# A change to a kernel

A Trainium2 kernel in raw Bass. Each change is traced through the code before it is run; then its result is given, and at the end why.

## The inputs

From the reference program:

~~~python
kernel_name = 'mk_gps_d1_gnn_r8_59c911'
~~~

The reference program's inputs, by name, type and shape:

~~~text
x: float32 [1250, 768]
src: int32 [21250]
dst: int32 [21250]
L0_gnn_norm_g: float32 [768]
L0_gnn_norm_b: float32 [768]
L0_gnn_W1: float32 [768, 768]
L0_gnn_a_src1: float32 [4, 192]
L0_gnn_a_dst1: float32 [4, 192]
L0_gnn_b1: float32 [768]
L0_gnn_W2: float32 [768, 192]
L0_gnn_a_src2: float32 [2, 96]
L0_gnn_a_dst2: float32 [2, 96]
L0_gnn_b2: float32 [192]
L0_gnn_Wu: float32 [960, 768]
L0_gnn_bu: float32 [768]
L0_mix_kqv_w: float32 [2304, 768]
L0_mix_kqv_b: float32 [2304]
L0_mix_proj_w: float32 [768, 768]
L0_mix_proj_b: float32 [768]
L0_mix_w: float32 [12, 32, 64]
L0_ffn_router_w: float32 [8, 768]
L0_ffn_w1: float32 [8, 256, 768]
L0_ffn_w2: float32 [8, 768, 256]
~~~

## The kernel

This version passes the check below. Parts that the changes do not touch are left out, as marked.

~~~python
import math
from contextlib import ExitStack
import concourse.bass as bass
from concourse import mybir
P = 128
def gps_layer(nc, x, src, dst, norm_g, norm_b, W1, a_src1, a_dst1, b1, W2, a_src2, a_dst2, b2, Wu, bu,
              kqvT, kq_b, v_b, projT, proj_b, mix_w, routerT, w1T, w2T, out):
    F32, F32R, BF16 = mybir.dt.float32, mybir.dt.float32r, mybir.dt.bfloat16
    I32, U32, U16, U8 = mybir.dt.int32, mybir.dt.uint32, mybir.dt.uint16, mybir.dt.uint8
    ALU, ACT, AX = mybir.AluOpType, mybir.ActivationFunctionType, mybir.AxisListType
    N, D = x.shape
    NT = -(-N // P)
    T = NT * P
    LAST = N - (NT - 1) * P
    KD = D // P
    HALF = D // 2
    H1, C1 = a_src1.shape
    H2, C2 = a_src2.shape
    MH, HD, M = mix_w.shape
    E, _, FI = w1T.shape
    GR = src.shape[1]
# ... lines 22 to 25 left out
    TAB = T * T
# ... lines 27 to 41 left out
    with ctx:
        def sb(name, shape, dt=F32):
            return ctx.enter_context(nc.sbuf_tensor("sb_" + name, shape, dt))
        ident, ones = sb("ident", [P, P]), sb("ones", [P, P])
        BW = (2 * KW - 1) * P
        before = sb("before", [P, BW])
# ... lines 48 to 51 left out
        rs1, rs2 = sb("rs1", [P, NT]), sb("rs2", [P, NT])
# ... lines 53 to 67 left out
        scol, a02 = sb("scol", [P, 2 * H1, NT]), sb("a02", [P, H1, NT])
# ... lines 69 to 83 left out
        def at(name, off, shape, dt=F32):
            return nc.alloc_sbuf_tensor_at(name, shape, dt, offset=BASE + off)
        EARLY = 178560
# ... lines 87 to 95 left out
        junk_m = before[:, :].bitcast(BF16)
        wa, wag = (at(n, EARLY + 2688 + 576 * i, [P, KD, NS]) for i, n in enumerate(("wa", "wag")))
        wag_hi, wag_lo = (at(n, EARLY + 3840 + 576 * i, [P, KD, NS], F32R) for i, n in enumerate(("wag_hi", "wag_lo")))
        xnT = (at("xnT_hi", 0, [P, KD, T], F32R), at("xnT_lo", 30720, [P, KD, T], F32R))
        xrow = at("xrow", 61440, [P, NT, D])
        kp = at("kp", 92480, [P, NT, MH * M])
        qpT = at("qpT", 92480, [P, 3, T])
        qn_lo = at("qn_lo", 92480, [P, 3, T], F32R)
# ... lines 104 to 107 left out
        qn_hi = [at("qn_hi0", 61440, [P, T], F32R), at("qn_hi1", 66560, [P, T], F32R)]
        W6 = KD * HALF * 4
        SL = [107840 + i * 2 * W6 for i in range(3)]
# ... lines 111 to 113 left out
        TAIL = SL[2] + 2 * W6
        kq = [[at(f"kq{i}{j}", TAIL + 4096 * i + 2048 * j, [P, 512]) for j in range(2)] for i in range(2)]
        whole = [at(f"whole{i}", SL[i], [P, KD, D]) for i in range(3)]
        KR, UR = 2, 5
# ... lines 118 to 120 left out
        qn_hi.append(at("qn_hi2", KEYS, [P, T], F32R))
        Dp = [at(f"Dp{i}", (71680, KEYS + 5120)[i], [P, 512]) for i in range(2)]
        ubuf = [at(f"ubuf{i}", TAIL + 1536 * i, [P, HALF]) for i in range(UR)]
        h1 = at("h1", 61440, [P, NT, H1, S1])
        cnt = [at(f"cnt{i}", SL[0] + 512 + 2560 * i if i < 7 else EARLY + 2560 * (i - 7), [P, T], U16) for i in range(NT)]
        ident_b = junk_d[:, 0:P]
        a_row = [at(f"a_row{h}", (98080, 103200, 92960, TAIL)[h], [P, T]) for h in range(H1)]
# ... lines 128 to 135 left out
        pen = [at(f"pen{i}", TAIL + 5120 + 2560 * i if i < 4 else SL[2] + 2560 * (i - 4), [P, T], BF16) for i in range(NT)]
        u1_row = [at(f"u1_row{h}", 98080 if h == 0 else 10240 * (h - 1), [P, T]) for h in range(H1)]
        u2_row = [at(f"u2_row{h}", 103200 if h == 0 else 10240 * h - 5120, [P, T]) for h in range(H1)]
        RING = 40960
        vbuf = [at(f"vbuf{i}", RING + 5120 * i, [P, T]) for i in range(2)]
        pbuf = [at(f"pbuf{i}", RING + 10240 + 5120 * i if i < 2 else 92960, [P, T]) for i in range(3)]
        ahead = at("ahead", 0, [P, KD, T])
# ... lines 143 to 152 stand in the diff
        wuoT = [at(f"wuoT{k}", (104320, 7680)[k], [P, KD, C2]) for k in range(2)]
        x1T = [at(f"x1T{i}", o, [P, 3, P]) for i, o in enumerate((104320, 105856, 38912))]
# ... lines 155 to 157 left out
        a2_row = [at(f"a2_row{h}", 5120 * h, [P, T]) for h in range(H2)]
        u1_row_b = [at(f"u1_row_b{h}", 10240 + 5120 * h, [P, T]) for h in range(H2)]
        u2_row_b = [at(f"u2_row_b{h}", 20480 + 5120 * h, [P, T]) for h in range(H2)]
        o2 = at("o2", 0, [P, NT, H2 * C2])
        x1 = at("x1", 61440, [P, NT, D])
        o2T = [[at(f"o2T{i}{j}", 7680 + 1024 * (2 * i + j), [C2, 2, P], F32R) for j in range(2)] for i in range(2)]
        junk_y = at("junk_y", 105472, [P, D], BF16)
        yrow = [at(f"yrow{i}", 108544 + 3072 * i, [P, D]) for i in range(4)]
        f1_all, f2_all = at("f1_all", 132512, [P, E, KD, FI]), at("f2_all", 12288, [P, E, 2, D])
        NP_ = (2 * N + E * (P - 1)) // P
# ... lines 168 to 172 left out
        lrow = at("lrow", TAIL, [EM, T])
# ... lines 174 to 178 left out
        def small(name, shape, dt=F32):
            size = 4 if dt != BF16 else 2
            here = spare[0]
            spare[0] += -(-math.prod(shape[1:]) * size // 32) * 32
            return at(name, here, shape, dt)
# ... lines 184 to 193 left out
        owner = small("owner", [P, NP_], I32)
        dm, dv, du = (small(n, [P, E]) for n in ("dm", "dv", "du"))
# ... lines 196 to 201 stand in the diff
        orow = [at(f"orow{i}", 61440 + 3072 * i, [P, D]) for i in range(3)]
        bank = [ctx.enter_context(nc.psum_tensor(f"bank{i}", [P, 512], F32)) for i in range(8)]
        def dram(name, shape, dt=F32):
            return nc.dram_tensor(name, shape, dt).ap()
        table = [dram(f"table{i}", (TAB + UNUSED, 1), U16) for i in range(2)]
        table_rows = [t[0:TAB, :].rearrange("(s d) o -> s (d o)", d=T) for t in table]
        key_d = dram("key_d", (GR, P))
        acc_d = dram("acc_d", (T, D))
        s_d, m_d = dram("s_d", (2 * H1 * NT, P)), dram("m_d", (H1 * 2 * NT, P))
        v_d, b1w2_d = dram("v_d", (D, D)), dram("b1w2_d", (1, WX))
        y_d = dram("y_d", (T, D))
        def row_of(d, k):
            return d.rearrange("(k t) p -> k (t p)", t=NT)[k:k + 1, :].broadcast_to([P, T])
        def sem(name):
            return ctx.enter_context(nc.semaphore(name))
# ... lines 217 to 241 left out
        ident_done, cnt_diag = sem("ident_done"), sem("cnt_diag")
        u_in = [sem(f"u_in{i}") for i in range(UR)]
        u_out = [sem(f"u_out{i}") for i in range(UR)]
        dots_done, s_out = sem("dots_done"), sem("s_out")
        a_in = [sem(f"a_in{i}") for i in range(H1)]
        cnt_in = [sem(f"cnt_in{i}") for i in range(NT)]
# ... lines 248 to 251 left out
        leak_done, z_done, e_done, p_done, p_used = (sem(n) for n in ("leak_done", "z_done", "e_done", "p_done", "p_used"))
        g_in, g_hi_done, g_split = sem("g_in"), sem("g_hi_done"), sem("g_split")
        rw_sum_done = sem("rw_sum_done")
# ... lines 255 to 261 stand in the diff
        soft_exp, prob_done, chosen_done = sem("soft_exp"), sem("prob_done"), sem("chosen_done")
        marks_done = sem("marks_done")
# ... lines 264 to 280 left out
        def reserve_fold(of_v, of_t):
            if of_v is not None:
                reserve("V", of_v, 0), reserve("V", of_v, 1)
            if of_t is not None:
                reserve("wT", of_t, 0), reserve("wT", of_t, 1)
        for j, name in enumerate(K_MAIN):
            reserve("k", *name)
            for t in SPAN_AT.get(j, ()):
# ... lines 289 to 308 left out
        for j, (c, m) in enumerate(Q_MAIN):
            reserve("q", c, m)
            if j and Q_MAIN[j - 1][1] % 2 == 0:
# ... lines 312 to 318 stand in the diff
            for t in range(NT):
# ... lines 320 to 331 left out
        for hf in range(2):
            for t in range(NT):
                reserve("h1", hf, t)
                for dt in PEN_AT.get((hf, t), ()):
# ... lines 336 to 342 left out
                reserve("agg", h, i)
# ... lines 344 to 350 stand in the diff
                    reserve("uR2", k, h, c)
        for t in range(NT + 1):
# ... lines 353 to 356 left out
            if t == SPREAD_AT:
# ... lines 358 to 370 left out
        reserve("pos"), reserve("list"), reserve("imp")
# ... lines 372 to 433 left out
        def _(sp):
            sp.dma_start(src_c[:, :], src).then_inc(edges_in, 16)
            sp.dma_start(dst_c[:, :], dst).then_inc(edges_in, 16)
            def load_weights(i):
# ... lines 438 to 441 left out
                if h is None:
# ... lines 443 to 476 left out
            def layer_weights(f, s):
                k, r0, r1 = SLOT_ROWS[s]
                of_rows = slice((3 * f + k) * P + r0, (3 * f + k) * P + r1)
                sp.dma_start(w2x[r0:r1, f, s, 0:C1], W2[of_rows, :]).then_inc(w2x_in, 16)
                for j, v in enumerate((a_src1, a_dst1)):
                    flat = v.rearrange("h c -> (h c)").rearrange("(c o) -> c o", o=1)
                    sp.dma_start(w2x[r0:r1, f, s, C1 + j:C1 + j + 1], flat[of_rows, :],
# ... lines 484 to 493 stand in the diff
                        sp.dma_start(gb_c[:, j, :], v.rearrange("o (k p) -> p (o k)", p=P),
# ... lines 495 to 510 left out
            for i in range(2 * NT + 3):
                hf, t = divmod(i, NT)
                if i < 2 * NT:
                    if i >= UR:
                        sp.wait_ge(u_out[i % UR], 16 * (i // UR))
                    sp.dma_start(ubuf[i % UR][0:rows(t), :],
                                 x[t * P:t * P + rows(t), hf * HALF:(hf + 1) * HALF]).then_inc(u_in[i % UR], 16)
                if i >= 3:
                    k = i - 3
                    hf, t = divmod(k, NT)
                    evacuated(sp, "u", hf, t)
                    sp.dma_start(acc_d[t * P:(t + 1) * P, hf * HALF:(hf + 1) * HALF],
# ... lines 523 to 531 stand in the diff
            sp.dma_start(row_b[:, 0:WX], b1w2_d.broadcast_to([P, WX])).then_inc(rows_in, 16)
            def shift_rows_out(h):
# ... lines 534 to 541 left out
            for t in range(NT):
                sp.dma_start(x1[:, t, :], acc_d[t * P:(t + 1) * P, :]).then_inc(x_in[t], 16)
# ... lines 544 to 554 left out
            for t in range(NT):
                evacuated(sp, "fin", t, 0), evacuated(sp, "fin", t, 1)
# ... lines 557 to 563 stand in the diff
        @block.gpsimd
        def _(pool):
            nc.gpsimd.memset(zero[:, :], 0).then_inc(zero_done, 1)
            nc.gpsimd.memset(first[:, :], OFFSET).then_inc(zero_done, 1)
            for m, v in ((ident, 0.0), (ones, 1.0), (wk, 0.0), (wq, 0.0), (negk, 0.0), (negq, 0.0)):
# ... lines 569 to 572 left out
            nc.gpsimd.affine_select(out=ident[:, :], in_=ident[:, :], compare_op=ALU.not_equal, fill=1.0, base=0,
# ... lines 574 to 579 left out
            for half in range(2):
                r, c = slice(HD * half, HD * (half + 1)), M * half
# ... lines 582 to 591 left out
            for i, tab in enumerate(table):
                blank = (first, zero)[i]
                view = tab.rearrange("(p a n) o -> p a (n o)", p=P, n=ZW)
                pool.dma_start(view, blank[:, :].unsqueeze(1).broadcast_to([P, view.shape[1], ZW])).then_inc(table_zeroed[i], 16)
# ... lines 596 to 611 left out
            for i in range(NT):
                r = slice(i * P, (i + 1) * P)
                pool.dma_start(cnt[i][:, :], table_rows[0][r, :]).then_inc(cnt_in[i], 16)
            for i in range(NT):
                r = slice(i * P, (i + 1) * P)
                pool.wait_ge(cnt_in[i], 16)
                pool.dma_start(cnt[i][:, :], table_rows[1][r, :], accum_op=ALU.add).then_inc(cnt_in[i], 16)
# ... lines 619 to 627 left out
            pool.wait_ge(p_used, AHEAD)
# ... lines 629 to 640 left out
            nc.gpsimd.memset(tri[:, :], 1.0).then_inc(tables_done, 1)
            pool.wait_ge(tables_done, 8)
# ... lines 643 to 650 stand in the diff
                pool.indirect_dma_start(ygot[a % 3][:, :], None, y_d, bass.IndirectOffsetOnAxis(ap=fetch[:, a:a + 1], axis=0),
                                        bounds_check=T - 1).then_inc(got[a % 3], 16)
            half_rows = out.rearrange("n (h c) -> (n h) c", h=2)
            def send_rows(a, hf):
# ... lines 655 to 660 left out
                pool.indirect_dma_start(half_rows, bass.IndirectOffsetOnAxis(ap=send[:, hf, a:a + 1], axis=0),
                                        orow[a % 3][:, hf * HALF:(hf + 1) * HALF], None,
                                        compute_op=ALU.add, bounds_check=2 * N - 1).then_inc(added_out[hf], 16)
# ... lines 664 to 685 left out
        def split_gain_hi(act, i):
            loaded(act, i)
            for k in range(KD):
                ins = nc.scalar.activation(w_hi[SLOT[i]][:, k, :], w_raw[SLOT[i]][:, k, :], ACT.Copy, scale=gb_c[:, 0, k:k + 1])
# ... lines 690 to 703 left out
        def _(act):
            steps = [0]
            def step(ins):
                steps[0] += 1
                ins.then_inc(act_step, 1)
                act.wait_ge(act_step, steps[0])
# ... lines 710 to 712 left out
            def root(n, tiles=slice(0, NT)):
# ... lines 714 to 719 left out
            root(1, slice(0, 4))
            split_half_hi(act, K0)
            x_high(SPANS[0])
            root(2, slice(4, 8))
            act.wait_ge(k_consts_in, 16 * K_CONST)
            act.wait_ge(bias_done, 4)
            def channels(j, name, col, w):
                b = finished(act, *name)
                step(nc.scalar.activation(kq[j % 2][0][:, 0:w], b[:, 0:w], ACT.Identity, bias=kqb_c[:, col:col + 1]))
                nc.scalar.activation(kq[j % 2][1][:, 0:w], kq[j % 2][0][:, 0:w], ACT.Square).then_inc(free(*name), 1)
            def k_features(hf, c, m):
# ... lines 731 to 733 left out
                nc.scalar.activation(kp[:, s // P:s // P + n, 64 * m:64 * (m + 1)],
                                     b[:, 0:64 * n].rearrange("p (t f) -> p t f", t=n), ACT.Exp,
                                     bias=lfs[:, 0:1]).then_inc(free("kf", hf, c, m), 1)
# ... lines 737 to 754 left out
            for j, (hf, c, m) in enumerate(K_MAIN):
                if j == 2:
                    root(3, slice(8, NT))
# ... lines 758 to 760 left out
                x_high(SPAN_AT.get(j, ()))
# ... lines 762 to 765 left out
                of_v, of_t = FOLD_AT.get(j, (None, None))
                if of_v is not None:
                    v_rows(of_v)
                if of_t is not None:
# ... lines 770 to 780 left out
            step(nc.scalar.activation(KVbd[:, :, :], ones[:, :].unsqueeze(1).broadcast_to([P, KD, P]), ACT.Copy, scale=0.0))
            def mixing_blocks():
                b = finished(act, "kvt")
                pairs = b[:, 0:MH * M].rearrange("p (k f) -> p k f", k=KD)
                for q in range(2):
                    for a in range(2):
                        r, f = slice(HD * a, HD * (a + 1)), M * a
# ... lines 788 to 792 left out
                for a in range(4):
                    r = slice(M * a, M * (a + 1))
                    ins = nc.scalar.activation(KD_[r, :, r], sums[r, :, r], ACT.Copy)
                    ins.then_inc(free("ksT"), 1) if a == 3 else step(ins)
            def q_features(c, g):
                s, w = CHUNKS[c]
                b = finished(act, "qf", c, g)
                nc.scalar.activation(qpT[:, g, s:s + w], b[:, 0:w], ACT.Exp, bias=lfs[:, 0:1]).then_inc(free("qf", c, g), 1)
            def d_out(g, c):
# ... lines 802 to 808 left out
                nc.scalar.activation(Dp[i % 2][:, 0:w], b[:, 0:w], ACT.Identity, bias=eps_c[:, 0:1]).then_inc(free("D", g, c), 1)
# ... lines 810 to 813 left out
            for j, (c, m) in enumerate(Q_MAIN):
# ... lines 815 to 834 left out
                for g, d_c in {11: ((0, 0), (1, 0)), 12: ((2, 0),), 15: ((0, 1), (1, 1)), 16: ((2, 1),)}.get(j, ()):
                    d_out(g, d_c)
                for g, d_c in {13: ((0, 0),), 14: ((1, 0), (2, 0)), 17: ((0, 1),)}.get(j, ()):
# ... lines 838 to 845 left out
            def weight_rows(hf):
                s = slice(hf * HALF, (hf + 1) * HALF)
# ... lines 848 to 850 left out
            def h1_out(hf, t):
                b = finished(act, "h1", hf, t)
                heads = h1[:, t, 2 * hf:2 * hf + 2, 0:SO].rearrange("p h (e c) -> p h e c", e=H2)
                nc.scalar.activation(heads[:, :, :, 0:C2], b[:, 0:HALF].rearrange("p (h e c) -> p h e c", h=2, e=H2),
                                     ACT.Copy, scale=rs2[:, t:t + 1]).then_inc(free("h1", hf, t), 1)
            def mask(dt, j):
                b = finished(act, "pen", dt, j)
                nc.scalar.activation(pen[dt][:, 640 * j:640 * (j + 1)], b.bitcast(U16)[:, 0:640], ACT.Relu, scale=-BIG,
                                     bias=big[:, 0:1]).then_inc(free("pen", dt, j), 1)
            def attention_steps(h0, u2_r, row_ready):
                def leak(i):
                    g = h0 * NT + i
                    h, st = i // NT, i % NT
                    if st == 0:
# ... lines 865 to 871 stand in the diff
                    nc.scalar.activation(weights_of(g), weights_of(g), ACT.Exp).then_inc(e_done, 1)
# ... lines 873 to 886 left out
            for hf in range(2):
                for t in range(NT):
                    h1_out(hf, t)
                    for dt in PEN_AT.get((hf, t), ()):
                        if dt == 4:
                            finished(act, "h1", 0, NT - 1)
                        if dt == 0:
                            for i in range(UR):
                                act.wait_ge(u_out[i], 16 * (2 * NT // UR))
# ... lines 896 to 905 left out
                    for i in LESS_AT.get((hf, t), ()):
                        nc.scalar.activation(cnt[i][:, :], cnt[i][:, :], ACT.Identity, bias=less_c[:, 0:1]).then_inc(cnt_done, 1)
# ... lines 908 to 911 left out
            def attention(begun, h0, heads, leak, weights, between):
                for i in range(heads * NT):
                    if begun <= i + 1 < heads * NT:
                        leak(i + 1)
                    if i > 0 or not h0 == 0:
                        weights(i)
                    between(i)
            def sums_out(i):
                of_head = {NT + 1: (0, 1), NT + 3: (2, 3), NT + 4: (4,)}
                if i in of_head:
                    for k in of_head[i]:
# ... lines 923 to 925 left out
                        for d in range(2):
                            ins = nc.scalar.activation(h2_rows[:, 2 * k + d, :], pv[:, d, 0:SO], ACT.Copy, scale=rec[:, 2 * k + d:2 * k + d + 1])
                        ins.then_inc(free("agg", 0, k), 1)
            attention(AHEAD, 0, H1, first_leak, first_exp, sums_out)
            for h in range(H2):
                rows_out("aR", (), h, a2_row[h])
            for t in range(NT + 1):
# ... lines 933 to 942 left out
                if t == SPREAD_AT:
# ... lines 944 to 946 left out
                if t in (SPREAD_AT + 2, SPREAD_AT + 3):
                    second_leak(t - SPREAD_AT - 2)
# ... lines 949 to 972 left out
            def squares(t):
# ... lines 974 to 976 left out
                nc.scalar.activation(junk_y[:, :], x1[:, t, :], ACT.Square, bias=lgs[:, t, E:E + 1],
# ... lines 978 to 986 stand in the diff
                    if t >= 2:
# ... lines 988 to 991 left out
                    for k in range(H2):
                        ins = nc.scalar.activation(o2T[t % 2][0][:, k, :], b[0:C2, k * P:(k + 1) * P], ACT.Identity, bias=b2c[:, k:k + 1])
# ... lines 994 to 1003 stand in the diff
            nc.scalar.activation(warm[:, 0:1], eps_c[:, :], ACT.Exp)
# ... lines 1005 to 1024 left out
        def _(dve):
            steps = [0]
            def step(ins):
                steps[0] += 1
                ins.then_inc(dve_step, 1)
                dve.wait_ge(dve_step, steps[0])
# ... lines 1031 to 1034 left out
            def inv_std_begin(mvt, tiles=slice(0, NT)):
                roots[0] += 1
                nc.vector.tensor_scalar(nt1[:, tiles], mvt[:, tiles, 1], EPS, None, ALU.add).then_inc(var_done, 1)
            def inv_std_end(rs, tiles=slice(0, NT)):
# ... lines 1039 to 1044 left out
            def inv_std(mvt, rs, tiles=slice(0, NT)):
                inv_std_begin(mvt, tiles)
                inv_std_end(rs, tiles)
            def rs2_ready():
                nc.vector.tensor_copy(a02[:, 0, :], rs2[:, :]).then_inc(rs2_done, 1)
# ... lines 1050 to 1063 left out
            nc.vector.scalar_tensor_tensor(out=key[:, :], in0=src_c[:, :], scalar=float(T), in1=dst_c[:, :],
# ... lines 1065 to 1075 left out
            def x_lo(tiles):
                for t in tiles:
                    for h in range(2):
                        s = (slice(None), slice(3 * h, 3 * h + 3), slice(t * P, (t + 1) * P))
# ... lines 1080 to 1083 left out
            for tiles in SPANS:
# ... lines 1085 to 1087 left out
                inv_std(mv, rs1, slice(tiles[0], tiles[-1] + 1))
# ... lines 1089 to 1091 left out
                if tiles[0] == 0:
                    dve.wait_ge(w_hi_done, 1)
                    first_block_lo(slice(0, P)).then_inc(block_split, 1)
                x_lo(tiles)
                if tiles[0] == 0:
                    first_block_lo(slice(P, HALF)).then_inc(w_split, 1)
            def compare_chunk(c):
# ... lines 1099 to 1108 left out
                s = slice(c * KC, (c + 1) * KC)
# ... lines 1110 to 1115 left out
            for c in range(NCH):
# ... lines 1117 to 1121 left out
                    step(nc.vector.tensor_tensor(mv2[:, :, 1], mv2[:, :, 1], rs1[:, :], ALU.mult))
                    inv_std_begin(mv2)
# ... lines 1124 to 1138 stand in the diff
                        ins = nc.vector.tensor_reduce(out=w2_slots[:, :, C1 + 2 + 2 * e + j], in_=w2_prod[:, :, :], op=ALU.add, axis=AX.X)
                        ins.then_inc(w2x_done, 1)
# ... lines 1141 to 1148 left out
            for g in range(3):
                for hf in range(2):
                    i, s = 2 * g + hf, slice(hf * HALF, (hf + 1) * HALF)
# ... lines 1152 to 1168 left out
            def u_out_tile(hf, t):
                i = hf * NT + t
                u = ubuf[i % UR][:, :]
                dve.wait_ge(u_in[i % UR], 16 * (i // UR + 1))
# ... lines 1173 to 1175 left out
            def score_columns():
# ... lines 1177 to 1179 left out
                step(nc.vector.tensor_tensor(s_all, sums, rs2[:, :].unsqueeze(2).broadcast_to([P, NT, NS]), ALU.mult))
                step(nc.vector.tensor_reduce(out=run[:, 0:2 * H2], op=ALU.add, axis=AX.X,
                                             in_=b[:, NS * NT + E:NS * (NT + 1)].rearrange("p (j h) -> p j h", h=H1)))
                nc.vector.tensor_tensor(scol[:, :, :].rearrange("p j t -> p t j"), s_all[:, :, 0:E], of_b,
                                        ALU.add).then_inc(free("dot"), 1)
                evacuated(dve, "dot")
                nc.vector.tensor_scalar(a02[:, :, :], scol[:, 0:H1, :], SLOPE, None, ALU.mult).then_inc(dots_done, 1)
            for hf in range(2):
                for t in range(NT):
# ... lines 1189 to 1194 left out
                                                ALU.subtract).then_inc(wag_done, 1)
                    if (hf, t) == (0, 6):
# ... lines 1197 to 1224 stand in the diff
                mx, mc = mxc[:, h:h + n, :], mcol[:, h:h + n, :]
                step(nc.vector.tensor_tensor(mx, mx, scol[:, heads + h:heads + h + n, :], ALU.add))
                step(nc.vector.scalar_tensor_tensor(out=mc, in0=mx, scalar=SLOPE, in1=mx, op0=ALU.mult, op1=ALU.max))
                sc = scol[:, heads + h:heads + h + n, :]
# ... lines 1229 to 1238 stand in the diff
                evacuated(dve, "wb", 0), evacuated(dve, "wb", 1)
                step(nc.vector.tensor_tensor(row_t[:, 0:HALF], row_t[:, 0:HALF], row_t[:, HALF:D], ALU.add))
# ... lines 1241 to 1258 left out
            def head_maxima(h, tiles):
                for dt in tiles:
                    evacuated(dve, "pen", dt, 0), evacuated(dve, "pen", dt, 1)
                    masked_max(pen[dt], a_row, (h,), dt)
# ... lines 1263 to 1289 left out
            def attention(h0, heads, row_ready, u1_r, stride, chans, out_rows, added, stage, nbank, per, between):
                seq = [(h, st) for h in range(heads) for st in range(NT)]
                def slot_read(i):
                    h, st = seq[i]
                    if st == NT - 1:
                        finished(dve, stage, h, nbank - 1)
                    else:
                        dve.wait_ge(p_used, (h0 + h) * (NT - 1) + st + 1)
                def scores(i):
                    h, st = seq[i]
                    g = h0 * NT + i
                    if i >= 3:
                        slot_read(i - 3)
# ... lines 1303 to 1309 stand in the diff
                    pv = b[:, 0:per * stride].rearrange("p (d c) -> p d c", d=per)
                    of_bank = slice(per * i, per * (i + 1))
# ... lines 1312 to 1329 left out
                out_at = {1: range(soon), 2: range(soon, (soon + nbank + 1) // 2), 3: range((soon + nbank + 1) // 2, nbank)}
                scores(0)
                between(-1)
                for i in range(len(seq)):
                    h, st = seq[i]
                    early = h > 0 and st == 1 or (h0 == 0 and i == 0)
                    if i + 1 < len(seq) and not early:
# ... lines 1337 to 1347 stand in the diff
                    for k in range(nbank):
# ... lines 1349 to 1360 left out
            for k in range(5):
                b = finished(dve, "agg", H1 - 1, k)
                step(nc.vector.reciprocal(rec[:, 2 * k:2 * k + 2], b[:, 0:2 * S1].rearrange("p (d c) -> p d c", d=2)[:, :, SO]))
                last_head(k, slice(C2, S2), False)
            of_scores = bias2.rearrange("p (e c) -> p e c", e=H2)[:, :, C2:S2].rearrange("p e j -> p j e")
            step(nc.vector.tensor_tensor(scol[:, 0:2 * H2, :].rearrange("p (j e) t -> p j e t", e=H2),
                                         h2[:, :, :, C2:S2].rearrange("p t e j -> p j e t"),
                                         of_scores.unsqueeze(3).broadcast_to([P, 2, H2, NT]), ALU.add))
            nc.vector.tensor_scalar(a02[:, 0:H2, :], scol[:, 0:H2, :], SLOPE, None, ALU.mult).then_inc(dots_done, 1)
            step(nc.vector.memset(h2[:, :, :, C2:S2], 1.0))
            for k in range(5):
                last_head(k, slice(0, C2), True)
# ... lines 1373 to 1382 left out
            def sums(t):
                dve.wait_ge(x_in[t], 32 if t < NT - 1 else 48)
                for hf in range(2):
                    a = x1[:, t, hf * HALF:(hf + 1) * HALF]
# ... lines 1387 to 1390 left out
            def root_begin(tiles):
                dve.wait_ge(sq_done, tiles[-1] + 1)
                roots[0] += 1
                s = slice(tiles[0], tiles[-1] + 1)
                nc.vector.tensor_scalar(nt1[:, s], mv3[:, s, 1], 1.0 / D, EPS, ALU.mult, ALU.add).then_inc(var_done, 1)
            def root_end(tiles):
                inv_std_end(rs2, slice(tiles[0], tiles[-1] + 1))
                s = slice(tiles[0], tiles[-1] + 1)
                nc.vector.tensor_tensor(a02[:, 0, s], rs2[:, s], lgs[:, s, E], ALU.mult).then_inc(rs3_done, 1)
# ... lines 1400 to 1434 left out
            step(nc.vector.scalar_tensor_tensor(out=rest, in0=one, scalar=-3.0e38, in1=pm[:, :, :], op0=ALU.mult, op1=ALU.add))
# ... lines 1436 to 1453 left out
            chosen_at = slice(0, 2 * NT)
# ... lines 1455 to 1468 left out
            nc.vector.tensor_tensor(pm[:, :, :], pm[:, :, :], over_e(rs2[:, :]), ALU.mult).then_inc(logits_done, 1)
            lb = finished(dve, "list")
# ... lines 1471 to 1473 left out
            nc.vector.sem_inc(free("list"), 1)
# ... lines 1475 to 1514 left out
            dummies = slice(2 * NT, NM)
# ... lines 1516 to 1559 left out
        def _(pe):
# ... lines 1561 to 1566 left out
            def transposes(name, piece, n, channels=P):
                b = take(pe, *name)
                for j in range(n):
                    ins = nc.tensor.transpose(b[0:channels, j * P:(j + 1) * P], piece(j), ident[:, :])
# ... lines 1571 to 1574 left out
            nc.tensor.transpose(b[:, 0:P], key[:, 0:P], ident[:, :])
            nc.tensor.transpose(b[0:GR - P, P:2 * P], key[:, P:GR], ident[:, :]).then_inc(full("keyT"), 1)
# ... lines 1577 to 1605 left out
            for j, (hf, c, m) in enumerate(K_MAIN):
# ... lines 1607 to 1618 left out
                x_turned(SPAN_AT.get(j, ()))
# ... lines 1620 to 1623 left out
                of_v, of_t = FOLD_AT.get(j, (None, None))
                if of_v is not None:
# ... lines 1626 to 1628 left out
                if of_t is not None:
# ... lines 1630 to 1654 left out
            def keys_by_values():
# ... lines 1656 to 1666 left out
                for g in range(3):
                    ins = nc.tensor.transpose(b[:, g * P:(g + 1) * P], ks_row[:, g * P:(g + 1) * P], ident[:, :])
# ... lines 1669 to 1725 left out
            def score_columns():
# ... lines 1727 to 1729 left out
                for c, (s, w) in enumerate(CHUNKS):
                    evacuated(pe, "sc", c)
                    for t in chunk_tiles(c):
                        ins = nc.tensor.transpose(b[:, NS * t:NS * (t + 1)], sc_row[c][:, t * P - s:(t + 1) * P - s],
                                                  ident[0:NS, 0:NS])
                ins.then_inc(full("dot"), 1)
            def spread_row(stage, k, h, cols):
                for c, (s, w) in enumerate(CHUNKS):
                    b = take(pe, stage, *k, h, c)
                    for t in chunk_tiles(c):
                        ins = mm(b[:, t * P - s:(t + 1) * P - s], cols[:, t:t + 1].broadcast_to([P, P]), ident[:, :], True, True)
                    ins.then_inc(full(stage, *k, h, c), 1)
            def max_rows(h):
                pe.wait_ge(m_done, h + 1)
# ... lines 1744 to 1750 stand in the diff
                    b = take(pe, "pen", dt, j).bitcast(BF16)
                    for i in range(5):
                        ins = nc.tensor.transpose(b[:, i * P:(i + 1) * P], cnt[5 * j + i].bitcast(BF16)[:, dt * P:(dt + 1) * P],
                                                  ident_b[:, :])
                    ins.then_inc(full("pen", dt, j), 1)
            evacuated_all(pe, "M")
            for hf in range(2):
                split_done(pe, U0 + hf)
                for t in range(NT):
# ... lines 1760 to 1762 left out
                    tok = slice(t * P, (t + 1) * P)
# ... lines 1764 to 1777 left out
                    if (hf, t) == (0, 8):
                        pe.wait_ge(dots_done, 1)
                        b = take(pe, "scT")
                        nc.tensor.transpose(b[0:2 * H1 * NT, 0:P], scol[:, :, :].rearrange("p k t -> p (k t)"),
                                            ident[:, :]).then_inc(full("scT"), 1)
            for hf in range(2):
                split_done(pe, A0 + hf)
                for t in range(NT):
# ... lines 1786 to 1789 left out
                    for dt in PEN_AT.get((hf, t), ()):
# ... lines 1791 to 1794 left out
                        max_rows(ROWS_AT[hf, t])
            def aggregate(stage, h0, heads, rhs, stride, nbank, per, between):
# ... lines 1797 to 1808 stand in the diff
                                ins.then_inc(full(stage, h, i), 1)
                        if st < NT - 1:
                            ins.then_inc(p_used, 1)
                        between(h, st)
            def keep_running(name, n):
                b = take(pe, *name)
                for _ in range(n):
                    nc.tensor.transpose(b[:, 0:P], ident[:, :], ident[:, :])
            aggregate("agg", 0, H1, lambda st, h: h1[:, st, h, :], S1, 5, 2, lambda h, st: None)
            pe.wait_ge(dots_done, 2)
            for h in range(H2):
                spread_row("aR", (), h, scol[:, h, :])
            pe.wait_ge(router_in, 16)
            pe.wait_ge(mean_done, 2)
            def upper_weights(k):
# ... lines 1824 to 1826 left out
                for m in range(KD - 1):
                    ins = nc.tensor.transpose(b[:, m * C2:(m + 1) * C2], wuo_raw[:, k, m * P:(m + 1) * P], ident[0:C2, 0:C2])
                ins.then_inc(full("wuT", k), 1)
            def last_weights():
                b = take(pe, "wuT", 2)
                for k in range(2):
                    nc.tensor.transpose(b[:, k * C2:(k + 1) * C2], wuo_raw[:, k, (KD - 1) * P:D], ident[0:C2, 0:C2])
                pe.wait_ge(rw_sum_done, 1)
                mm(b[:, 2 * C2:2 * C2 + EM], ones[:, :], rw_sum[:, :], True, True)
                for k in range(H2):
                    ins = nc.tensor.transpose(b[0:C2, 2 * P + k * P:2 * P + (k + 1) * P], b2_r[:, k * C2:(k + 1) * C2], ident[:, :])
# ... lines 1838 to 1846 left out
            def between_units(h, st):
                if (h, st) in ((0, 3), (0, 4)):
                    upper_weights(st - 3)
                if (h, st) == (0, 5):
                    last_weights()
                if (h, st) == (1, 0):
# ... lines 1853 to 1857 left out
            for t in range(NT + 1):
                if t < NT:
                    pe.wait_ge(x_in[t], 32 if t < NT - 1 else 48)
                    for h in range(2):
                        transposes(("rT", t, h), lambda j: x1[:, t, (3 * h + j) * P:(3 * h + j + 1) * P], 3)
# ... lines 1863 to 1868 left out
                if t == SPREAD_AT:
                    spread_shifts(0)
            b = take(pe, "lr")
            for t in range(NT):
                evacuated(pe, "lrT", t)
                ins = nc.tensor.transpose(b[:, t * EM:(t + 1) * EM], lrow[:, t * P:(t + 1) * P], ident[0:EM, 0:EM])
            ins.then_inc(full("lr"), 1)
            spread_shifts(1)
            aggregate("agg2", H1, H2, lambda st, h: h2[:, st, h, 0:C2 + 1], S2, 2, 5, between_units)
# ... lines 1878 to 1909 left out
            by_place("list", mark_m, range(2 * NT), 2 * NP_)
            def turn_rows(a):
                pe.wait_ge(got[a % 3], 16 * (a // 3 + 1))
                for h in range(2):
                    transposes(("yT", a, h), lambda j: ygot[a % 3][:, (3 * h + j) * P:(3 * h + j + 1) * P], 3)
            def turn_hidden(a):
                evacuated(pe, "F", a)
                b = take(pe, "hT", a)
                for m in range(2):
                    ins = nc.tensor.transpose(b[:, m * P:(m + 1) * P], hrow[a % 2][:, m * P:(m + 1) * P], ident[:, :])
# ... lines 1920 to 1963 left out
def kernel(**inputs):
# ... lines 1965 to 1968 left out
    n, d = a["x"].shape
# ... lines 1970 to 1972 left out
    def edge_columns(v):
        v = np.concatenate([v, np.full(groups * P - edges, pad_node, v.dtype)])
        return v.reshape(groups, P).T
# ... lines 1976 to 1997 left out
~~~

## The check

Each version is built for the chip and then run in the instruction-level simulator with its race detector on. The run must end, and the outputs must be finite and agree with the reference within bounds. A version can fail by a data race, a semaphore race, a deadlock, NaN or inf, wrong values, a read of memory that it has not written, or a refusal by the build. The simulator fills memory that was never written with NaN and refuses most reads of bytes that still belong to an earlier tile.

## Change 1, to the kernel above

~~~diff
--- before.py
+++ after.py
@@ -143,10 +143,15 @@
         AHEAD = 2
         def in_fives(v):
             return v.rearrange("p (a b) -> p a b", a=5)
+        def rows_of(g, v):
+            return in_fives(v) if g < AHEAD else v[:, 0:N]
         def leaky_of(g):
-            return ahead[:, 0:5, 512 * g:512 * g + 256] if g < AHEAD else in_fives(vbuf[g % 2][:, :])
+            return ahead[:, 0:5, 512 * g:512 * g + 256] if g < AHEAD else rows_of(g, vbuf[g % 2])
         def weights_of(g):
-            return ahead[:, 0:5, 512 * g + 256:512 * g + 512] if g < AHEAD else in_fives(pbuf[g % 3][:, :])
+            return ahead[:, 0:5, 512 * g + 256:512 * g + 512] if g < AHEAD else rows_of(g, pbuf[g % 3])
+        def block_of(g, dt):
+            s = dt % 2 * P
+            return weights_of(g)[:, dt // 2, s:s + P] if g < AHEAD else pbuf[g % 3][:, dt * P:(dt + 1) * P]
         DE = D + EM
         wuo_hi, wuo_lo = at("wuo_hi", SL[1], [C2, 2, DE], F32R), at("wuo_lo", 98080, [C2, 2, DE], F32R)
         wuo_raw = at("wuo_raw", 98080, [C2, 2, DE])
@@ -196,6 +201,8 @@
         outside = small("outside", [P, E], BF16)
         ends_at = at("ends_at", 94848, [P, NP_, E])
         ygot = [at(f"ygot{i}", 120832 + 3072 * i, [P, D]) for i in range(3)]
+        yrow += ygot
+        YR = len(yrow)
         ygT = [at(f"ygT{i}", (181664, 105472)[i], [P, KD, P]) for i in range(2)]
         hrow = [at(f"hrow{i}", (184736, 130048)[i], [P, FI]) for i in range(2)]
         hgT = [at(f"hgT{i}", (131072, 96256)[i], [P, 2, P]) for i in range(2)]
@@ -255,7 +262,7 @@
         rw_sum = mv[:, :, :].rearrange("p t c -> p (t c)")[:, 0:EM]
         mean_done, sq_done, rs3_done = sem("mean_done"), sem("sq_done"), sem("rs3_done")
         y_done, tables_done = sem("y_done"), sem("tables_done")
-        y_out = [sem(f"y_out{i}") for i in range(4)]
+        y_out = [sem(f"y_out{i}") for i in range(YR)]
         f_in = sem("f_in")
         logits_done = sem("logits_done")
         rec_done = sem("rec_done")
@@ -312,7 +319,8 @@
                 reserve("qf", Q_MAIN[j - 1][0], Q_MAIN[j - 1][1] // 2)
             for name in after_q(j):
                 reserve(*name)
-        PEN_AT = {(0, 1): [0], (0, 2): [1], (0, 3): [2], (0, 4): [3], (0, 9): [4, 5], (1, 0): [6, 7], (1, 1): [8, 9]}
+        FIRST_MASKS = (1, 2, 3, 0)
+        PEN_AT = {(0, 0): [1], (0, 1): [2], (0, 2): [3], (0, 3): [0], (0, 9): [4, 5], (1, 0): [6, 7], (1, 1): [8, 9]}
         ROWS_AT = {(1, 3): 0, (1, 6): 1}
         LESS_AT = {(1, 2): [0, 1], (1, 3): [2, 3], (1, 4): [4, 5], (1, 5): [6, 7], (1, 6): [8, 9]}
         for hf in range(2):
@@ -344,7 +352,7 @@
         for h in range(H2):
             for c in range(3):
                 reserve("aR", h, c)
-        SPREAD_AT = 5
+        SPREAD_AT = 7
         def reserve_spread(h):
             for k in range(2):
                 for c in range(3):
@@ -484,10 +492,10 @@
                                  allow_slow_non_contiguous=True).then_inc(w2x_in, 16)
             for c in range(5, NCH):
                 load_keys(c)
-                if c == 6:
+                if c == 5:
                     finished(sp, "k", 0, 2, 2)
                     sp.wait_ge(w2x_blank, 2)
-                for f, s in {6: ((0, 0), (0, 1), (0, 2)), 7: ((0, 3), (1, 0), (1, 1)), 8: ((1, 2), (1, 3))}.get(c, ()):
+                for f, s in {5: ((0, 0), (0, 1), (0, 2)), 6: ((0, 3), (1, 0), (1, 1)), 7: ((1, 2), (1, 3))}.get(c, ()):
                     layer_weights(f, s)
                 if c == 10:
                     for j, v in enumerate((norm_g, norm_b, b1)):
@@ -523,9 +531,10 @@
                                  ubuf[k % UR][:, :]).then_inc(u_out[k % UR], 16)
             evacuated(sp, "scT")
             sp.wait_ge(s_out, 16)
-            for i in range(UR):
-                sp.wait_ge(u_out[i], 16 * (2 * NT // UR))
             for h in range(H1):
+                if h == H1 - 1:
+                    for i in range(UR):
+                        sp.wait_ge(u_out[i], 16 * (2 * NT // UR))
                 sp.dma_start(a_row[h][:, :], row_of(s_d, h)).then_inc(a_in[h], 16)
             load_weights(A0 + 1)
             sp.dma_start(b2_r, b2.broadcast_to([P, H2 * C2])).then_inc(rows_in, 16)
@@ -557,7 +566,7 @@
                 sp.dma_start(out[t * P:t * P + rows(t), :], x1[0:rows(t), t, :]).then_inc(out_sent, 16)
             for t in range(NT):
                 sp.wait_ge(y_done, t + 1)
-                sp.dma_start(y_d[t * P:(t + 1) * P, :], yrow[t % 4][:, :]).then_inc(y_out[t % 4], 16)
+                sp.dma_start(y_d[t * P:(t + 1) * P, :], yrow[t % YR][:, :]).then_inc(y_out[t % YR], 16)
             sp.wait_ge(out_sent, 16 * NT)
             for i in range(2):
                 sp.wait_ge(added_out[i], 16 * NP_)
@@ -643,8 +652,8 @@
             nc.gpsimd.affine_select(out=tri[:, :], in_=tri[:, :], compare_op=ALU.is_ge, fill=0.0, base=-1,
                                     pattern=[[1, P]], channel_multiplier=-1).then_inc(tables_done, 1)
             pool.wait_ge(fetch_done, 1)
-            for i in range(4):
-                pool.wait_ge(y_out[i], 16 * len(range(i, NT, 4)))
+            for i in range(YR):
+                pool.wait_ge(y_out[i], 16 * len(range(i, NT, YR)))
             def fetch_rows(a):
                 if a >= 3:
                     finished(pool, "yT", a - 3, 0), finished(pool, "yT", a - 3, 1)
@@ -865,7 +874,7 @@
                         row_ready(act, h)
                     if i >= 2:
                         act.wait_ge(z_done, g - 1)
-                    nc.scalar.activation(leaky_of(g), in_fives(u2_r[h][:, :]), ACT.Identity, bias=a02[:, h, st:st + 1]).then_inc(leak_done, 1)
+                    nc.scalar.activation(leaky_of(g), rows_of(g, u2_r[h][:, :]), ACT.Identity, bias=a02[:, h, st:st + 1]).then_inc(leak_done, 1)
                 def weights(i):
                     g = h0 * NT + i
                     act.wait_ge(z_done, g + 1)
@@ -978,9 +987,9 @@
                                      accum_out=mv3[:, t, 1:2]).then_inc(sq_done, 1)
             def normal_rows(t):
                 act.wait_ge(rs3_done, 1 if t in ROOTS[0] else 2)
-                if t >= 4:
-                    act.wait_ge(y_out[t % 4], 16 * (t // 4))
-                nc.scalar.activation(yrow[t % 4][:, :], x1[:, t, :], ACT.Identity, scale=rs2[:, t:t + 1],
+                if t >= YR:
+                    act.wait_ge(y_out[t % YR], 16 * (t // YR))
+                nc.scalar.activation(yrow[t % YR][:, :], x1[:, t, :], ACT.Identity, scale=rs2[:, t:t + 1],
                                      bias=a02[:, 0, t:t + 1]).then_inc(y_done, 1)
             for t in range(NT + 1):
                 if t < NT:
@@ -994,10 +1003,11 @@
                     ins.then_inc(hi_done, 1)
                 if t == NT - 1:
                     root(5, slice(0, 6))
+                if t == NT:
+                    normal_rows(0)
                 if t >= 2:
                     squares(t - 2)
             squares(NT - 1)
-            normal_rows(0)
             root(6, slice(6, NT))
             for t in range(1, NT):
                 normal_rows(t)
@@ -1124,15 +1134,14 @@
                 if c == 12:
                     inv_std_end(rs2)
                     rs2_ready()
-                if c == 4:
+                if c == 3:
                     finished(dve, "k", 0, 2, 2)
                     nc.vector.memset(w2x[P // 2:P, :, 1, :], 0.0).then_inc(w2x_blank, 1)
                     nc.vector.memset(w2x[0:P // 2, :, 2, :], 0.0).then_inc(w2x_blank, 1)
-                if c == 8:
+                if c == 7:
                     dve.wait_ge(w2x_in, 16 * 24)
                     dve.wait_ge(rows_in, 32)
-                if c in (8, 9):
-                    e = c - 8
+                for e in range(H2) if c == 7 else ():
                     for j, r in enumerate((as2_r, ad2_r)):
                         step(nc.vector.tensor_tensor(w2_prod[:, :, :], w2_slots[:, :, e * C2:(e + 1) * C2],
                                                      r[:, e * C2:(e + 1) * C2].unsqueeze(1).broadcast_to([P, 8, C2]), ALU.mult))
@@ -1197,28 +1206,29 @@
                         score_columns()
                     if (hf, t) == (0, 7):
                         split_gain_lo(dve, A0)
+                    if (hf, t) == (1, 8):
+                        nc.vector.tensor_copy(ident_b[:, :], ident[:, :]).then_inc(ident_done, 1)
+                        for i in range(NT):
+                            r = slice(i * P, (i + 1) * P)
+                            dve.wait_ge(cnt_in[i], 32)
+                            nc.vector.tensor_tensor(cnt[i][:, r], cnt[i][:, r], ident[:, :], ALU.add).then_inc(cnt_diag, 1)
                     if (hf, t) == (0, 9):
                         b = finished(dve, "scT")
                         nc.vector.tensor_copy(srow[:, :], b[0:2 * H1 * NT, 0:P]).then_inc(free("scT"), 1)
-            nc.vector.tensor_copy(ident_b[:, :], ident[:, :]).then_inc(ident_done, 1)
             step(nc.vector.memset(h1[:, :, :, SO:S1], 1.0))
             of_heads = s_all.rearrange("p t (j h) -> p t h j", h=H1)
             for e in range(H2):
                 step(nc.vector.tensor_copy(h1[:, :, :, e * S2 + C2:(e + 1) * S2], of_heads[:, :, :, 2 + 2 * e:4 + 2 * e]))
-            for i in range(NT):
-                r = slice(i * P, (i + 1) * P)
-                dve.wait_ge(cnt_in[i], 32)
-                nc.vector.tensor_tensor(cnt[i][:, r], cnt[i][:, r], ident[:, :], ALU.add).then_inc(cnt_diag, 1)
             maxima = [0]
             def masked_max(pen_t, rows_a, hs, dt):
                 if maxima[0]:
                     dve.wait_ge(max_done, maxima[0])
                 maxima[0] += 1
                 for h in hs:
-                    if rows_a is a_row and dt == 0:
+                    if rows_a is a_row and dt == FIRST_MASKS[0]:
                         dve.wait_ge(a_in[h], 16)
                     ins = nc.vector.tensor_tensor_reduce(
-                        out=junk_m[:, :], in0=rows_a[h][:, :], in1=pen_t[:, :], scale=1.0, scalar=-3e38,
+                        out=junk_m[:, 0:N], in0=rows_a[h][:, 0:N], in1=pen_t[:, 0:N], scale=1.0, scalar=-3e38,
                         op0=ALU.subtract, op1=ALU.max, accum_out=mxc[:, h, dt:dt + 1])
                     step(ins) if h != hs[-1] else ins.then_inc(max_done, 1)
             def leaky_max(heads, h, n):
@@ -1229,10 +1239,10 @@
                 step(nc.vector.tensor_tensor(ucol[:, h:h + n, 0, :], sc, mc, ALU.subtract))
                 nc.vector.scalar_tensor_tensor(out=ucol[:, h:h + n, 1, :], in0=sc, scalar=SLOPE, in1=mc, op0=ALU.mult,
                                                op1=ALU.subtract).then_inc(m_done, 1)
-            for dt in range(4):
+            for dt in FIRST_MASKS:
                 evacuated(dve, "pen", dt, 0), evacuated(dve, "pen", dt, 1)
                 masked_max(pen[dt], a_row, range(H1), dt)
-                if dt == 2:
+                if dt == 3:
                     split_gain_lo(dve, A0 + 1)
             def bias_of_layer():
                 dve.wait_ge(rows_in, 112)
@@ -1303,7 +1313,9 @@
                     if st == 0:
                         row_ready(dve, h)
                     dve.wait_ge(leak_done, g + 1)
-                    nc.vector.scalar_tensor_tensor(out=weights_of(g), in0=in_fives(u1_r[h][:, :]), scalar=scol[:, h, st:st + 1],
+                    if AHEAD <= g < AHEAD + 3:
+                        step(nc.vector.memset(pbuf[g % 3][:, N:T], 1.0))
+                    nc.vector.scalar_tensor_tensor(out=weights_of(g), in0=rows_of(g, u1_r[h][:, :]), scalar=scol[:, h, st:st + 1],
                                                    in1=leaky_of(g), op0=ALU.add, op1=ALU.max).then_inc(z_done, 1)
                 def bank_out(h, i):
                     b = finished(dve, stage, h, i)
@@ -1337,11 +1349,15 @@
                         scores(i + 1)
                     dve.wait_ge(e_done, h0 * NT + i + 1)
                     w = weights_of(h0 * NT + i)
-                    nc.vector.scalar_tensor_tensor(out=w, in0=w, scalar=2.0, in1=in_fives(cnt[st][:, :]),
+                    nc.vector.scalar_tensor_tensor(out=w, in0=w, scalar=2.0, in1=rows_of(h0 * NT + i, cnt[st][:, :]),
                                                    op0=ALU.min, op1=ALU.mult).then_inc(p_done, 1)
-                    for k in out_at.get(st, ()) if h else ():
+                    banks = list(out_at.get(st, ())) if h else []
+                    split = early and h > 1 and len(banks) > 1
+                    for k in banks:
                         bank_out(h - 1, k)
-                    if early:
+                        if split and k == banks[0]:
+                            scores(i + 1)
+                    if early and not split:
                         scores(i + 1)
                     between(i)
                 if stage == "agg2":
@@ -1744,7 +1760,7 @@
                 b = take(pe, "mT", h)
                 nc.tensor.transpose(b[0:2 * NT, 0:P], ucol[:, h, :, :].rearrange("p k t -> p (k t)"), ident[:, :]).then_inc(full("mT", h), 1)
             def mask_tile(dt):
-                if dt == 0:
+                if dt == FIRST_MASKS[0]:
                     pe.wait_ge(cnt_diag, NT)
                     pe.wait_ge(ident_done, 1)
                 for j in range(2):
@@ -1797,12 +1813,12 @@
                 for h in range(heads):
                     for st in range(NT):
                         pe.wait_ge(p_done, (h0 + h) * NT + st + 1)
-                        score = weights_of((h0 + h) * NT + st)
+                        g = (h0 + h) * NT + st
                         for dt in range(NT):
                             i, d = dt // per, dt % per
                             b = take(pe, stage, h, i) if st == 0 and d == 0 else psum(stage, h, i)
                             v = rhs(st, h)
-                            ins = nc.tensor.matmul(b[:, d * stride:d * stride + v.shape[-1]], score[:, dt // 2, dt % 2 * P:(dt % 2 + 1) * P],
+                            ins = nc.tensor.matmul(b[:, d * stride:d * stride + v.shape[-1]], block_of(g, dt),
                                                    v, start=st == 0 and d == 0,
                                                    stop=st == NT - 1, skip_group_check=True)
                             if st == NT - 1 and d == per - 1:
~~~

### Trace

**1. The hunks in order, no judgement.**
- `rows_of` and `block_of` are new. From `g >= AHEAD`, `vbuf`, `pbuf`, u rows and `cnt` are used over `0:N`; matmul blocks come from contiguous `pbuf`.
- `yrow += ygot` makes seven y buffers and seven `y_out` semaphores.
- First masks run in order 1, 2, 3, 0, one tile earlier. `SPREAD_AT` goes 5 to 7.
- The W2 loads, blanks and products move one chunk earlier; both `e` run at `c == 7`.
- SP waits for `u_out` only before `a_row[3]`. SP, ACT and Pool use `YR`.
- `normal_rows(0)` moves before `squares(8)`.
- `ident_b` and the count diagonals move into DVE's u loop at (1,8).
- Maxima run over `0:N`. `pbuf` tails get 1.0.
- `scores(i + 1)` can follow the first `bank_out`. The PE operand becomes `block_of`.

**2. Do the new row views cover what PE reads?**
NT is 10 and T is 1280 (`xnT` parts 30720 bytes apart, KD = 6). For g = 0, 1 the view stays `ahead`, and `block_of` gives the old `[:, dt // 2, dt % 2 * P ...]` block. For g = 2 the exp and multiply fill only `pbuf[2][:, 0:N]`, while PE reads up to column 1280. The tail is written by `step(nc.vector.memset(pbuf[g % 3][:, N:T], 1.0))` at g = 2, 3, 4, which are buffers 2, 0, 1. At g = 3 and 4, `slot_read(i - 3)` waits for tiles held in `ahead`, and this is the first use of each buffer. `step` completes the memset before z, and PE waits for the later `p_done`. At g = 5 `pbuf[2]` is reused; its tail stays from g = 2. Every byte has a writer.

**3. What do padded destinations get?**
The real columns keep their arithmetic. A padded column has weight 1 for g ≥ 2, so its denominator is positive, and numerator and result are finite. As sources in layer 2, padded rows meet real columns through `cnt`, whose padding edges join only `pad_node` to itself, so they add zero.

**4. The shortened maximum.**
A real destination has only real sources and its diagonal, all inside `0:N`. A padded destination now has no allowed source, so its maximum is near `-BIG`. `ucol` then becomes large and positive for that column. Can it harm? In layer 1 only g = 0, 1 process padded columns. Exp may overflow there, but `op0=ALU.min` with 2.0 acts before the multiplication by `cnt`, so no inf times zero arises. Layer 2 has g ≥ 40 and stops at N. In `spread_row` a large finite value times an identity zero is zero. `BIG` is not printed; a finite value suffices. A transient inf remains possible, but it does not reach an output.

**5. `a_row` without the early wait.**
`a_row[0]` to `[2]` occupy 92960 to 108320, over `qn_lo` (92480 to 107840), which u matmuls may still read. Is that ordered? SP issues these after its loop to `k = 19`, which calls `evacuated(sp, "u", hf, t)` for every tile. All u matmuls have ended by then. `a_row[1]` reaches 480 bytes into SL[0], and `cnt[0]` starts at SL[0] + 512. `ubuf` spans TAIL to TAIL + 7680; only `a_row[3]` at TAIL meets it, and the wait of 64 on all five `u_out` stands before it: 20 tiles over 5.

**6. Mask order.**
`pen[1]` to `pen[3]` span TAIL + 7680 to TAIL + 15360, clear of `ubuf` and ending at 178496, below EARLY. `pen[0]` starts at TAIL + 5120, over `ubuf[3]` and `ubuf[4]`; `if dt == 0` still waits for all `u_out`, now at (0,3). PE's first tile is 1, matched by `if dt == FIRST_MASKS[0]` for `cnt_diag`, and DVE takes `a_in` at tile 1. DVE consumes 1, 2, 3, 0, the order in which ACT makes them. `split_gain_lo(dve, A0 + 1)` stays after the third mask.

**7. Diagonals at (1,8).**
DVE can now stop on `cnt_in[i]` ≥ 32 with u(1,9) not yet evacuated. SP's later stores wait for it, but the printed Pool loads do not. Pool's gate before the loads (lines 596 to 611) is left out. The printed facts show no cycle, and the same holds for other uses of `junk_d`.

**8. W2 earlier.**
SP after `load_keys(5)` waits for blanks that DVE writes at c = 3; the distance was also two chunks before. All eight pieces times three DMAs give 24, issued by SP's c = 7, and DVE waits at its c = 7. KR = 2, and the spacing is unchanged. The conditional iterable runs e = 0, 1; four increments of `w2x_done` remain. Each product is stepped before its reduction. Whether PE can reach k(0,2,2) before DVE's c = 3 depends partly on left-out splits.

**9. `SPREAD_AT` 7.**
ACT's leaks fall at t = 9 and 10, both inside `range(NT + 1)`. PE's spread and the reservation both use the same constant.

**10. Seven y buffers.**
`ygot` occupies 120832 to 130048. `wuo_hi` starts at 126272, and the gap to `f1_all` suggests it ends by 132512. So `yrow[5]` and `yrow[6]` lie on weights that PE reads. Is a write early? Only `normal_rows(0)` moved, and it writes `yrow[0]` at 108544. Rows 5 and 6 follow `squares(NT - 1)`, which squares the finished x1 of tile 9; that needs the last product. The wait inside `squares` is left out.
Row 7 waits for `y_out[0]` ≥ 16. Pool waits for 32 on indices 0 to 2 and 16 on 3 to 6 before fetching into `ygot`, which closes reuse. Three more semaphores are taken; their total cannot be formed.

**11. `normal_rows(0)` before `squares(8)`.**
It waits for `rs3_done` 1. ROOTS[0] needs six squares, done by t = 7, and ACT's root 5 is at t = 9. Could DVE begin the second root, needing ten squares, before ending the first? Then `inv_std_end` would count root 6, which ACT ran only after `normal_rows(0)` even before the change; the old version would have hung. So the first end comes first. ACT has already issued every `o2T` at t = 10.

**12. Split bank output.**
It acts for h = 2, 3 at st = 1. `scores` for st = 2 waits for the previous head's last bank to be full, which PE reaches before the new head. The remaining `bank_out` calls follow without depending on later scores. ACT's head-0 evacuation falls at h = 1, which `h > 1` excludes.

**13. Weighing.**
No certain fault appears. Among the remaining possibilities are a Pool gate against (1,8), an aliasing in left-out lines, and a transient inf in padding. The riskiest new access is PE's read of `pbuf[:, N:T]`, closed by the stepped memset at g = 2, 3, 4. The forecast is a pass.

Verdict before the run: it passes the check (chance of passing: 75 in 100).

### Result

The version produced NaN or inf.

~~~text
NonfiniteError: dt.float32@ahead_150_set+256:[[7680, 128], [1280, 5], [1, 256]]_acted has 3840 nonfinite elements, 2.34375%
~~~

## Trying a fix

Steps 4 and 13 foresee this inf. Reported 3840 is 128 partitions times 30 padded columns, in `ahead` at +256, the exp of g = 0. The 0:N maximum leaves padded destinations near -`BIG`, and the check rejects the overflow before `ALU.min`. Tile `NT - 1` alone needs its padded sources back.

~~~diff
--- before.py
+++ after.py
@@ -1225,9 +1225,10 @@
                     dve.wait_ge(max_done, maxima[0])
                 maxima[0] += 1
+                width = T if dt == NT - 1 else N
                 for h in hs:
                     if rows_a is a_row and dt == FIRST_MASKS[0]:
                         dve.wait_ge(a_in[h], 16)
                     ins = nc.vector.tensor_tensor_reduce(
-                        out=junk_m[:, 0:N], in0=rows_a[h][:, 0:N], in1=pen_t[:, 0:N], scale=1.0, scalar=-3e38,
+                        out=junk_m[:, 0:width], in0=rows_a[h][:, 0:width], in1=pen_t[:, 0:width], scale=1.0, scalar=-3e38,
                         op0=ALU.subtract, op1=ALU.max, accum_out=mxc[:, h, dt:dt + 1])
                     step(ins) if h != hs[-1] else ins.then_inc(max_done, 1)
~~~

The last tile holds every padded destination, and its maximum again includes each one's own diagonal, as in the passing version. The exp of g = 0 and 1 then stays finite, and nine tiles keep 0:N. No storage or count changes, since the full width was read before. A fault in buffer reuse may still be hidden, because the run stopped early; a pass is likelier. Chance of passing: 82 in 100.

The patched version passed the check.

The run confirms that the full-width maximum on tile `NT - 1` removes the nonfinite values; the patched version was not run on a chip. By the code the patch cures the fault for the check by giving padded destinations a real maximum. It gives up the shortened maximum on one tile of ten and keeps the rest of the change. `masked_max` is shared, so the printed code shows no second place to mend.

## Why change 1 failed

The deciding rule is the check's: a version fails by NaN or inf, and the message shows that this covers an intermediate value. Before the change, the maximum over all of T and the diagonal added to every `cnt` tile protected these columns. On a chip the outputs should survive by the code's arithmetic: `op0=ALU.min` with 2.0 precedes the multiplication, and later g skip those columns. That was not run.

On a chip. Only the checker objects to this; by the code and the pages no harm to the result on a chip follows (not run).

The trace in hindsight. Step 4 reached the overflow and then dismissed it with "a transient inf remains possible, but it does not reach an output". By the code's arithmetic the inf indeed reaches no output, but that does not settle the check, which lists "NaN or inf" as a failure without limiting it to outputs. The false sentence of step 4 is "a finite value suffices": a finite `BIG` can still make Exp overflow. Step 13 listed the inf again but ranked it as only possible, and its forecast of a pass was wrong.

The printed code showed more than a possibility. `leaky_max` subtracts `mc`, about `-SLOPE * BIG`, so the argument of Exp in a padded column is of the order of `SLOPE * BIG` on every schedule. Neither size is printed, but a masking penalty is normally large, and the run shows that it was large enough to overflow.

Step 13's other worries, the Pool gate at (1,8) and aliasing in left-out lines, also stand in the patched version and did not fail there in the simulator.

To carry over. When a softmax maximum is narrowed to the real columns, check whether any exponential still runs over the padded ones: an overflow there fails a check on intermediate values even if a later clamp removes it.
